# A change to a kernel

A Trainium2 kernel in raw Bass. Each change is traced through the code before it is run; then its result is given, and at the end why.

## The inputs

From the reference program:

~~~python
kernel_name = 'mk_gnn_resnorm_d4_gnn_r32_0ad430'
~~~

The reference program's inputs, by name, type and shape:

~~~text
x: float32 [3125, 128]
src: int32 [53125]
dst: int32 [53125]
edge_attr_20: float32 [53125, 20]
edge_attr_64: float32 [53125, 64]
edge_weight: float32 [53125]
L0_gnn_eps: float32 [4]
L0_gnn_W1: float32 [4, 32, 128]
L0_gnn_b1: float32 [4, 32]
L0_gnn_g1: float32 [4, 32]
L0_gnn_bt1: float32 [4, 32]
L0_gnn_W2: float32 [4, 32, 32]
L0_gnn_b2: float32 [4, 32]
L0_gnn_g2: float32 [4, 32]
L0_gnn_bt2: float32 [4, 32]
L0_gnn_W3: float32 [4, 128, 32]
L0_gnn_b3: float32 [4, 128]
L1_gnn_W1: float32 [128, 320]
L1_gnn_b1: float32 [128]
L1_gnn_W2: float32 [128, 128]
L1_gnn_b2: float32 [128]
L1_gnn_U1: float32 [128, 256]
L1_gnn_c1: float32 [128]
L1_gnn_U2: float32 [128, 128]
L1_gnn_c2: float32 [128]
L2_gnn_W1: float32 [3, 128, 256]
L2_gnn_W2: float32 [3, 256, 128]
L2_gnn_gamma: float32 [3, 256]
L2_gnn_beta: float32 [3, 256]
L2_gnn_t: float32 [3]
L3_gnn_W_in: float32 [128, 128]
L3_gnn_b_in: float32 [128]
L3_gnn_W_f: float32 [128, 20]
L3_gnn_b_f: float32 [128]
L3_gnn_W_out: float32 [128, 128]
L3_gnn_b_out: float32 [128]
~~~

## The kernel

This version passes the check below. Parts that the changes do not touch are left out, as marked.

~~~python
import numpy as np
import concourse.bass as bass
import concourse.mybir as mybir
from contextlib import ExitStack
F32, BF16, F16 = mybir.dt.float32, mybir.dt.bfloat16, mybir.dt.float16
I32, I16 = mybir.dt.int32, mybir.dt.int16
ALU = mybir.AluOpType
ACT = mybir.ActivationFunctionType
AX = mybir.AxisListType
N = 3125
E = 53125
D = 128
P = 125
NT = N // P
NC = E // P
# ... lines 16 to 21 stand in the diff
ACT_P = [0, 2, 4]
DVE_P = [1, 3, 5, 6]
GL, GH = 4, 32
FE, FR = 64, 20
ROW = 24
ONE_C, RCUT_C, DST_C, SRC_C = 20, 21, 22, 23
AL, AH = 3, 256
EPS_MSG = 1e-7
EPS_BN = 1e-5
EPS_LN = 1e-5
BAND = 64.0
REACH = 70.0
LOG2 = float(np.log(2.0))
R_ADJ, R_DST, R_SRC, R_BAND = 0, 3, 6, 9
NR = 10
class Steps:
    def __init__(self, eng, sem, base=0, apart=False):
        self.eng, self.sem, self.base, self.n, self.apart = eng, sem, base, 0, apart
    def __call__(self, ins):
        self.n += 1
        ins.then_inc(self.sem, 1)
# ... lines 43 to 47 left out
        self.region, self.at, self.end = region, at, end or region.shape[1]
    def __call__(self, rows, cols, dt=F32):
# ... lines 50 to 54 left out
def build(nc, a, out):
    ctx = ExitStack()
    with ctx, nc.allow_non_contiguous_dma(reason="small columns"):
        used, held = {}, []
        def sem(name):
            used[name] = used.get(name, 0) + 1
            held.append(nc.alloc_semaphore(f"{name}_{used[name]}"))
            return held[-1]
# ... lines 63 to 67 left out
        adj_all = ctx.enter_context(nc.sbuf_tensor("adj", [P, NT * N + 1], F16))
        adj = adj_all[:, 0:NT * N].rearrange("p (s n) -> p s n", n=N)
        work = ctx.enter_context(nc.sbuf_tensor("work", [128, 4 * N], F32))
        small = ctx.enter_context(nc.sbuf_tensor("small", [128, 1256], F32))
        ranges = ctx.enter_context(nc.sbuf_tensor("ranges", [1, NR * NT], I32))
        ident = ctx.enter_context(nc.sbuf_tensor("ident", [128, 128], F32))
        ps = ctx.enter_context(nc.psum_tensor("ps", [128, 8, 512], F32))
        T = [work[:, k * N:(k + 1) * N] for k in range(4)]
        p_rows = nc.dram_tensor("p_rows", (N, D), F32, kind="Internal").ap()
        h_rows = nc.dram_tensor("h_rows", (N, D), F32, kind="Internal").ap()
        edge_rows = nc.dram_tensor("edge_rows", (E, ROW), F32, kind="Internal").ap()
        deg_row = nc.dram_tensor("deg_row", (1, N), F32, kind="Internal").ap()
        x_kept = nc.dram_tensor("x_kept", (D, N), F32, kind="Internal").ap()
        G = dict(nc=nc, adj_words=adj_all[:, :].bitcast(F32), a=a, out=out, sem=sem, adj=adj, work=work, small=small, ranges=ranges, ident=ident,
# ... lines 82 to 95 left out
def load_range(eng, ranges, row, w, hi):
    return [eng.value_load(ranges[0:1, bass.ds(w + NT * (row + k), 1)], min_val=lo, max_val=top)
            for k, (lo, top) in enumerate(((0, NC), (1, hi), (0, 1 << 20)))]
def prepare(G, keep):
    nc, a, sem, work, ranges, ident, ps = (G[k] for k in ("nc", "a", "sem", "work", "ranges", "ident", "ps"))
# ... lines 101 to 104 left out
    cmm, tile_lo, chunk_id, chunk_rev = w_(CR, 2 * CJ), w_(CR, NT), w_(CR, CJ), w_(CR, CJ)
    hit, hit2, keys, keym = w_(CR, NT * CJ), w_(CR, NT * CJ), w_(CR, 2 * NT), w_(CR, 2 * NT)
    table, tmp, fix, whole = w_(1, NR * NT), w_(1, NT), w_(1, NT), w_(1, NT, I32)
# ... lines 108 to 110 left out
    before, ones = w_(P, P, BF16), w_(P, P, BF16)
    hot = w_(P, NC, BF16)
    s_load, s_const, s_v = sem("indices_loaded"), sem("constants_ready"), sem("vector_step")
    s_keys, s_keym, s_hot, s_rank = sem("keys_ready"), sem("keys_reduced"), sem("bin_hot"), sem("bin_ranked")
    s_p = sem("pool_step")
    with nc.Block() as block:
        @block.sync
        def _(eng):
            eng.dma_start(raw_s, a["src_cols"][:, :]).then_inc(s_load, 16)
            eng.dma_start(raw_d, a["dst_cols"][:, :]).then_inc(s_load, 16)
            eng.dma_start(raw_r, a["weight_cols"][:, :]).then_inc(s_load, 16)
            eng.dma_start(rows_i, a["dst"].rearrange("(r c) -> r c", r=CR)).then_inc(s_load, 16)
        @block.gpsimd
        def _(eng):
# ... lines 125 to 132 left out
            eng.affine_select(out=ident[:, :], in_=ident[:, :], compare_op=ALU.not_equal, fill=1.0, base=0,
                              pattern=[[-1, 128]], channel_multiplier=1).then_inc(s_const, 1)
            eng.affine_select(out=before, in_=before, compare_op=ALU.is_gt, fill=0.0, base=0,
                              pattern=[[1, P]], channel_multiplier=-1).then_inc(s_const, 1)
# ... lines 137 to 139 left out
        def _(eng):
            eng.wait_ge(s_const, 6)
            with eng.Fori(0, NT) as h:
                eng.wait_ge(s_hot, h + 1)
                eng.matmul(ps[0:P, 0, 0:NC], before, hot, start=True, stop=True)
                eng.matmul(ps[0:P, 1, 0:NC], ones, hot, start=True, stop=True).then_inc(s_rank, 1)
        @block.vector
        def _(eng):
            step = Steps(eng, s_v)
            eng.wait_ge(s_load, 64)
            eng.wait_ge(s_const, 6)
# ... lines 151 to 177 left out
            eng.tensor_reduce(keys[:, NT:2 * NT], g3, axis=AX.X, op=ALU.max).then_inc(s_keys, 1)
# ... lines 179 to 187 left out
            with eng.Fori(0, NT) as h:
                inner = Steps(eng, s_v, h * 6 + at)
                eng.tensor_scalar(hot, hi, bin_id[:, bass.ds(h, 1)], None, ALU.is_equal).then_inc(s_hot, 1)
                eng.wait_ge(s_rank, h + 1)
                rank, total = ps[0:P, 0, 0:NC], ps[0:P, 1, 0:NC]
# ... lines 193 to 200 left out
            step(eng.tensor_scalar(whole_b, pos_f, 1.0 / P, None, ALU.mult))
            step(eng.tensor_copy(hi, whole_b))
            step(eng.tensor_scalar(fixb, hi, float(P), None, ALU.mult))
            step(eng.tensor_tensor(fixb, fixb, pos_f, ALU.is_gt))
            step(eng.tensor_tensor(hi, hi, fixb, ALU.subtract))
            step(eng.tensor_scalar(fixb, hi, float(P), float(P), ALU.mult, ALU.add))
            step(eng.tensor_tensor(fixb, fixb, pos_f, ALU.is_le))
            step(eng.tensor_tensor(hi, hi, fixb, ALU.add))
            step(eng.tensor_scalar(fixb, hi, -float(P), None, ALU.mult))
            step(eng.tensor_tensor(fixb, pos_f, fixb, ALU.add))
            step(eng.tensor_scalar(fixb, fixb, float(NC), None, ALU.mult))
            step(eng.tensor_tensor(pos_f, fixb, hi, ALU.add))
            def row(k):
                return table[:, k * NT:(k + 1) * NT]
            def ceil_div(out, x, size):
                step(eng.tensor_scalar(whole, x, 1.0 / size, None, ALU.mult))
                step(eng.tensor_copy(out, whole))
                step(eng.tensor_scalar(fix, out, float(size), None, ALU.mult))
                step(eng.tensor_tensor(fix, fix, x, ALU.is_lt))
                step(eng.tensor_tensor(out, out, fix, ALU.add))
                step(eng.tensor_scalar(fix, out, float(size), float(-size), ALU.mult, ALU.add))
                step(eng.tensor_tensor(fix, fix, x, ALU.is_ge))
                step(eng.tensor_tensor(out, out, fix, ALU.subtract))
# ... lines 224 to 233 stand in the diff
            start = row(R_ADJ)
            step(eng.tensor_scalar(start, keym[0:1, 0:NT], -1.0, float(NC), ALU.mult, ALU.add))
            step(eng.tensor_scalar(start, start, float(NC - 3), None, ALU.min))
            step(eng.tensor_scalar(tmp, start, 3.0, None, ALU.add))
            step(eng.tensor_tensor(tmp, keym[0:1, NT:2 * NT], tmp, ALU.max))
# ... lines 239 to 250 stand in the diff
                                                ("nc", "a", "sem", "work", "ranges", "ident", "ps", "adj"))
    small, edge_rows = G["small"], G["edge_rows"]
    src_f, dst_f, pos_f, meta = (keep[k] for k in ("src_f", "dst_f", "pos_f", "meta"))
    w_ = Words(work, 0, 6400)
    iota16 = w_(P, N, I16)
    src_hot, dst_hot = [w_(P, N, BF16) for _ in range(2)], [w_(P, P, BF16) for _ in range(2)]
    counts, zero16, ident16 = w_(P, N, F16), small[:, 0:63].bitcast(BF16)[0:P, 0:P], small[:, 64:127].bitcast(F16)[0:P, 0:P]
    s_ = Words(small, 128)
    pay = [s_(P, ROW) for _ in range(U)]
    idx = [s_(P, 1, I32) for _ in range(U)]
    s_iota, s_const = sem("iota_ready"), sem("constants_ready")
    s_hot, s_free = [sem("hots_ready") for _ in range(2)], [sem("hots_free") for _ in range(2)]
    s_tile, s_even, s_odd = sem("tile_counted"), sem("even_pieces_copied"), sem("odd_pieces_copied")
    s_tr, s_trs, s_trv = sem("blocks_transposed"), sem("blocks_stored_scalar"), sem("blocks_stored_vector")
# ... lines 265 to 269 left out
    def block_store(w, g):
        n = len(groups[g])
        return (adj[:, groups[g][0]:groups[g][-1] + 1, bass.ds(w * P, P)],
                banks[g % 2][0:P, 0:128 * n].rearrange("p (b q) -> p b q", q=128)[:, :, 0:P])
    with nc.Block() as block:
        @block.sync
        def _(eng):
            def fill(q, first):
                for k in range(U):
                    if not first:
                        eng.wait_ge(s_sc[k], q * 16)
                    eng.dma_start(pay[k][:, 0:FR], a["edge_attr_20"][bass.ds((q * U + k) * P, P), :]).then_inc(s_attr[k], 16)
# ... lines 282 to 298 left out
        def _(eng):
            def place(q, k, first):
# ... lines 301 to 305 left out
                eng.activation(idx[k], pos_f[:, bass.ds(q * U + k, 1)], ACT.Copy).then_inc(s_pay[k], 1)
            for k in range(U):
                place(0, k, True)
            def tile(w, rows):
# ... lines 310 to 312 left out
                eng.wait_ge(s_tile, w + 1)
                for j in ACT_P:
                    _, c0, cw = PIECES[j]
                    ins = eng.activation(counts[:, c0:c0 + cw], ps[0:P, j, 0:cw], ACT.Copy)
                ins.then_inc(s_even, 1)
                for i, g in enumerate((0, 2)):
                    eng.wait_ge(s_tr, w * 4 + g + 1)
                    eng.activation(*block_store(w, g), ACT.Copy).then_inc(s_trs, 1)
# ... lines 321 to 325 left out
        def _(eng):
            eng.memset(zero16, 0.0).then_inc(s_const, 1)
            eng.tensor_copy(ident16, ident[0:P, 0:P]).then_inc(s_const, 1)
            eng.wait_ge(s_iota, 1)
            with eng.Fori(0, NT) as w:
                start, count, before = load_range(eng, ranges, R_ADJ, w, (NC + 2) // 2)
                with eng.Fori(0, count) as i:
                    c, t = nc.s_assert_within(start + i * 2, 0, NC - 1), before + i
                    for k in range(2):
# ... lines 335 to 337 left out
                        eng.tensor_scalar(src_hot[k], iota16, src_f[:, bass.ds(c + k, 1)], None,
                                          ALU.is_equal).then_inc(s_hot[k], 1)
                eng.wait_ge(s_tile, w + 1)
                for j in DVE_P:
                    _, c0, cw = PIECES[j]
                    ins = eng.tensor_copy(counts[:, c0:c0 + cw], ps[0:P, j, 0:cw])
# ... lines 344 to 379 left out
def gin(G):
    nc, a, sem, small, ident, ps, adj, T, deg_row = (
        G[k] for k in ("nc", "a", "sem", "small", "ident", "ps", "adj", "T", "deg_row"))
    s_ = Words(small)
# ... lines 384 to 389 left out
    stats, mv, sd, scale, shift, tmp = s_(GH, 6 * NP), s_(GH, 2), s_(GH, 1), s_(GH, 1), s_(GH, 1), s_(GH, 1)
    epsc = s_(GH, 1)
    YW = 3 * GH + 2
# ... lines 393 to 395 left out
    X, S, zb, h = T[1], T[2], T[3][0:GH, :], T[2][0:GH, :]
    halves = [(0, 0, 16), (1, 16, NT)]
    s_load, s_merge, s_v, s_a = sem("weights_loaded"), sem("merge_ready"), sem("vector_step"), sem("scalar_step")
# ... lines 399 to 402 left out
    s_zb, s_var, s_sd, s_aff, s_h = ([sem(f"{n}{i}") for i in (1, 2)] for n in
                                     ("biased", "variance", "deviation", "affine", "hidden"))
# ... lines 405 to 407 left out
        def _(eng):
            for dst, src in ((T[0], a["x"]), (w1, a["gin_w1"]), (w2, a["gin_w2"]), (w3, a["gin_w3"]),
                             (b3, a["gin_b3"]),
                             (eps, a["gin_eps"].rearrange("(o l) -> o l", o=1).to_broadcast([D, GL]))):
                eng.dma_start(dst, src).then_inc(s_load, 16)
            for i, name in enumerate(("b1", "g1", "bt1", "b2", "g2", "bt2")):
                eng.dma_start(vec[:, i * GL:(i + 1) * GL], a["gin_" + name]).then_inc(s_load, 16)
# ... lines 415 to 540 left out
def layernorm(G, save_degree=False):
    nc, sem, small, ps, T, deg_row = (G[k] for k in ("nc", "sem", "small", "ps", "T", "deg_row"))
    s_ = Words(small)
    ones, epsc = s_(D, D), s_(D, 1)
    z, d, sq = T[1], T[2], T[3]
    s_const, s_z, s_mean, s_d, s_sq = (sem(n) for n in ("constants_ready", "residual_added", "mean_ready",
                                                        "centred", "squared"))
# ... lines 548 to 550 left out
        def _(eng):
            if save_degree:
                eng.dma_start(deg_row[:, :], T[2][3 * GH:3 * GH + 1, :]).then_inc(s_deg, 16)
                eng.wait_ge(s_deg, 16)
# ... lines 555 to 571 left out
        def _(eng):
            eng.wait_ge(s_const, 1)
            for j, c0, cw in PIECES:
                eng.wait_ge(s_z, j + 1)
                eng.matmul(ps[:, j, 0:cw], ones, z[:, c0:c0 + cw], start=True, stop=True).then_inc(s_mean, 1)
            for j, c0, cw in PIECES:
                eng.wait_ge(s_sq, j + 1)
                eng.matmul(ps[:, j, 0:cw], ones, sq[:, c0:c0 + cw], start=True, stop=True).then_inc(s_var, 1)
        @block.scalar
        def _(eng):
            for j, c0, cw in PIECES:
                eng.wait_ge(s_d, j + 1)
                eng.activation(sq[:, c0:c0 + cw], d[:, c0:c0 + cw], ACT.Square).then_inc(s_sq, 1)
            eng.wait_ge(s_const, 1)
            for j, c0, cw in PIECES:
                eng.wait_ge(s_var, j + 1)
                eng.activation(sq[:, c0:c0 + cw], ps[:, j, 0:cw], ACT.Sqrt, bias=epsc).then_inc(s_sd, 1)
def edge_mlp(G):
    nc, a, sem, work, small, ranges, ident, ps, T, p_rows, deg_row = (
        G[k] for k in ("nc", "a", "sem", "work", "small", "ranges", "ident", "ps", "T", "p_rows", "deg_row"))
    x, R = T[0], T[2]
# ... lines 593 to 599 left out
    hots = r_(P, U * P)
    hot = [hots[:, k * P:(k + 1) * P] for k in range(U)]
    dst_i = hots[:, 0:NC].bitcast(I32)
    tile_lo, iota, b1 = r_(P, NT), r_(P, P), r_(P, D)
    idx = [r_(P, 1, I32) for _ in range(U)]
    s_ = Words(small)
    attr = [s_(FE, P) for _ in range(U)]
    w1e, zero = s_(FE, D), s_(1, D)
    hot_t = [s_(P, P) for _ in range(3)] + [r_(P, P) for _ in range(U - 3)]
    groups = [(g, range(4 * g, min(NT, 4 * g + 4))) for g in range((NT + 3) // 4)]
    s_load, s_const, s_v = sem("weights_loaded"), sem("constants_ready"), sem("vector_step")
    s_rows, s_p, s_q, s_prow = sem("rows_ready"), sem("p_read_out"), sem("q_read_out"), sem("p_rows_written")
    s_idx, s_g, s_attr = sem("index_ready"), [sem("row_gathered") for _ in range(U)], [sem("attributes") for _ in range(U)]
    s_hot, s_tr, s_ht = sem("hot_ready"), sem("hot_transposed"), sem("hot_t_ready")
    s_pre, s_sum, s_relu, s_agg = sem("products_ready"), sem("preactivation"), sem("relu_ready"), sem("edges_summed")
    s_tile, s_ev = sem("tile_summed"), sem("tile_read_out")
    SUM = ps[:, 7, 0:P]
    def units(eng, body, begin=None, end=None):
        with eng.Fori(0, NT) as w:
            start, count, before = load_range(eng, ranges, R_DST, w, NC // U)
            if begin:
                begin(w)
            with eng.Fori(0, count) as u:
                body(w, nc.s_assert_within(start + u * U, 0, NC - U), before + u)
            if end:
                end(w)
# ... lines 626 to 637 left out
            def body(w, c, q):
                for k in range(U):
                    eng.wait_ge(s_pre, q * U + k + 1)
                    eng.dma_start(attr[k], a["edge_attr_64"][:, bass.ds((c + k) * P, P)]).then_inc(s_attr[k], 16)
# ... lines 642 to 650 left out
            def body(w, c, q):
                for k in range(U):
                    eng.wait_ge(s_agg, q * U + k + 1)
                    eng.tensor_copy(idx[k], src_i[:, bass.ds(c + k, 1)]).then_inc(s_idx, 1)
                    eng.wait_ge(s_idx, q * U + k + 1)
                    eng.nop(nofuse=True)
                    eng.indirect_dma_start(rows[k], None, p_rows[:, :],
                                           bass.IndirectOffsetOnAxis(ap=idx[k], axis=0)).then_inc(s_g[k], 16)
# ... lines 659 to 671 left out
            def body(w, c, q):
                for k in range(U):
                    eng.wait_ge(s_agg, q * U + k + 1)
                    eng.tensor_scalar(hot[k], iota, tile_lo[:, bass.ds(w, 1)], dst_f[:, bass.ds(c + k, 1)],
                                      ALU.add, ALU.is_equal).then_inc(s_hot, 1)
                for k in range(U):
                    eng.wait_ge(s_pre, q * U + k + 1 + U)
                    eng.wait_ge(s_g[k], q * 16 + 16)
                    eng.tensor_tensor(rows[k], ps[0:P, k, 0:D], rows[k], ALU.add).then_inc(s_sum, 1)
# ... lines 681 to 687 left out
                def transposed(k):
                    eng.wait_ge(s_tr, q * U + k + 1)
                    eng.activation(hot_t[k], ps[0:P, 5 + k % 2, 0:P], ACT.Copy).then_inc(s_ht, 1)
# ... lines 691 to 703 left out
            def end(w):
                eng.wait_ge(s_tile, w + 1)
                eng.activation(R[:, bass.ds(w * P, P)], SUM, ACT.Copy).then_inc(s_ev, 1)
# ... lines 707 to 726 left out
            def begin(w):
                eng.wait_ge(s_ev, w + 1)
                eng.nop(nofuse=True)
                eng.matmul(SUM, zero, zero[:, 0:P], start=True, stop=False, skip_group_check=True)
            def body(w, c, q):
                def transpose(k):
                    eng.wait_ge(s_hot, q * U + k + 1)
                    if k >= 2:
                        eng.wait_ge(s_ht, q * U + k - 1)
                    eng.transpose(ps[0:P, 5 + k % 2, 0:P], hot[k], ident[0:P, 0:P]).then_inc(s_tr, 1)
# ... lines 737 to 742 left out
                def total(k):
                    eng.wait_ge(s_relu, q * U + k + 1)
                    eng.matmul(SUM, rows[k], hot[k], start=False, stop=False, skip_group_check=True).then_inc(s_agg, 1)
# ... lines 746 to 760 left out
            def end(w):
                eng.matmul(SUM, zero, zero[:, 0:P], start=False, stop=True, skip_group_check=True).then_inc(s_tile, 1)
# ... lines 763 to 767 left out
    s_load, s_m, s_mo = sem("weights_loaded"), sem("messages_ready"), sem("messages_read_out")
    s_u, s_uo, s_o = sem("hidden_ready"), sem("hidden_read_out"), sem("update_ready")
    with nc.Block() as block:
        @block.sync
        def _(eng):
            for dst, src in ((w2, a["mlp_w2"]), (u1a, a["mlp_u1a"]), (u1b, a["mlp_u1b"]), (u2, a["mlp_u2"]),
                             (b2, a["mlp_b2"].rearrange("(o c) -> o c", o=1)), (deg, deg_row),
                             (c1, a["mlp_c1"].rearrange("(c o) -> c o", o=1)),
                             (c2, a["mlp_c2"].rearrange("(c o) -> c o", o=1))):
                eng.dma_start(dst, src).then_inc(s_load, 16)
# ... lines 778 to 791 left out
        def _(eng):
            for j, c0, cw in PIECES:
                eng.wait_ge(s_m, j + 1)
                eng.tensor_copy(agg[:, c0:c0 + cw], ps[:, j, 0:cw]).then_inc(s_mo, 1)
            for j, c0, cw in PIECES:
                eng.wait_ge(s_o, j + 1)
                eng.tensor_scalar(out[:, c0:c0 + cw], ps[:, j, 0:cw], c2, None, ALU.add)
        @block.scalar
        def _(eng):
            for j, c0, cw in PIECES:
                eng.wait_ge(s_u, j + 1)
                eng.activation(R[:, c0:c0 + cw], ps[:, j, 0:cw], ACT.Relu, bias=c1).then_inc(s_uo, 1)
def genconv(G):
    nc, a, sem, small, ranges, ident, ps, adj, T, x_kept = (
        G[k] for k in ("nc", "a", "sem", "small", "ranges", "ident", "ps", "adj", "T", "x_kept"))
# ... lines 807 to 809 left out
    s_ = Words(small)
# ... lines 811 to 818 left out
    stats, mv, sd, scale, shift, tmp, epsc = (s_(D, n) for n in (6 * NP, 2, 1, 2, 2, 1, 1))
# ... lines 820 to 823 left out
    s_z, s_e, s_m, s_f = sem("exponents_ready"), sem("exp_ready"), sem("message_ready"), sem("weighted_ready")
    s_tr, s_hi, s_rest, s_mid, s_parts = (sem(n) for n in ("transposed", "high_ready", "rest_ready", "middle_ready",
                                                           "parts_ready"))
    s_used, s_sum, s_dena, s_denv = (sem(n) for n in ("parts_used", "piece_summed", "den_by_scalar", "den_by_vector"))
    s_inv, s_num, s_agg, s_h = sem("den_step"), sem("sums_combined"), sem("aggregate_step"), sem("node_input_ready")
# ... lines 829 to 835 left out
    def tiles(eng, body, middle=None):
# ... lines 837 to 846 left out
    with nc.Block() as block:
# ... lines 848 to 861 left out
        def _(eng):
            with eng.Fori(0, AL) as l:
                eng.wait_ge(s_spread, l + 1)
                eng.nop(nofuse=True)
                eng.partition_all_reduce(top, spread, D, bass.bass_isa.ReduceOp.max).then_inc(s_top, 1)
# ... lines 867 to 977 left out
        def _(eng):
            with eng.Fori(0, AL) as l:
# ... lines 980 to 982 left out
                with eng.Fori(0, count) as b:
                    r = before + b
                    def exponential(q, s, k, first):
                        n = r * (2 * NT) + q * NT + s
                        eng.wait_ge(s_z, r * 4 + (2 if first else 4))
                        eng.wait_ge(s_tr, n + (2 if first else 1))
                        eng.activation(e[k], tile_cols(z, s), ACT.Exp).then_inc(s_e, 1)
# ... lines 990 to 997 left out
                    for q in range(2):
                        exponential(q, 0, 0, True)
                        exponential(q, 1, 1, False)
                        def body(s, k, first, last):
                            high(q, s, k, first)
                            if not last and not (isinstance(s, int) and s >= 23):
                                exponential(q, s + 2, k, False)
                        tiles(eng, body)
                        if q == 0:
                            for j in ACT_P:
                                _, c0, cw = PIECES[j]
                                eng.wait_ge(s_sum, r * (2 * NP) + j + 2)
                                eng.activation(den[:, c0:c0 + cw], ps[:, j, 0:cw], ACT.Copy).then_inc(s_dena, 1)
                for k in range(2):
                    for j, c0, cw in PIECES:
                        eng.wait_ge(s_h1, l * (2 * NP) + k * NP + j + 1)
                        eng.activation(h1[k][:, c0:c0 + cw], ps[:, j, 0:cw], ACT.Copy).then_inc(s_h1o, 1)
                    eng.wait_ge(s_var, l * 2 + k + 1)
                    eng.activation(sd, mv[:, 1:2], ACT.Sqrt, bias=epsc).then_inc(s_sd, 1)
                for j, c0, cw in PIECES:
                    for k in range(2):
                        if j == 0:
                            eng.wait_ge(s_aff, l * 2 + k + 1)
                        eng.activation(h1[k][:, c0:c0 + cw], h1[k][:, c0:c0 + cw], ACT.Relu,
                                       bias=shift[:, k:k + 1], scale=scale[:, k:k + 1]).then_inc(s_r1, 1)
# ... lines 1023 to 1027 left out
        def _(eng):
            for s, n in ((s_xa, 1), (s_xv, 1), (s_num, 1), (s_tr, 2), (s_used, 1), (s_sum, 1), (s_parts, 1), (s_fin, 1)):
                for _ in range(n):
                    eng.nop(nofuse=True).then_inc(s, 1)
            with eng.Fori(0, AL) as l:
                eng.wait_ge(s_band, l + 1)
                eng.nop(nofuse=True)
                count, before = bands(eng, l)
# ... lines 1036 to 1038 left out
                with eng.Fori(0, count) as b:
                    r = before + b
                    for q in range(2):
                        def transpose(s, k):
                            n = r * (2 * NT) + q * NT + s
                            eng.wait_ge(s_e, n + 1) if q == 0 else eng.wait_ge(s_f, r * NT + s + 1)
                            eng.wait_ge(s_parts, n + 1)
                            eng.transpose(MISC, e[k], ident[:, :]).then_inc(s_tr, 1)
                        def products(s, k, first, last):
                            n = r * (2 * NT) + q * NT + s
                            eng.wait_ge(s_parts, n + 2)
                            for i in range(3):
                                for j, c0, cw in PIECES:
# ... lines 1052 to 1058 left out
                                    if isinstance(s, int):
                                        cols = adj[:, s, c0:c0 + cw]
                                    else:
                                        cols = adj[:, bass.ds(s, 1), c0:c0 + cw].rearrange("p o c -> p (o c)")
                                    ins = eng.matmul(ps[:, j, 0:cw], parts[k][:, i * D:(i + 1) * D], cols,
                                                     start=first and i == 0, stop=last and i == 2,
                                                     skip_group_check=True)
                                    if last and i == 2:
                                        ins.then_inc(s_sum, 1)
                            if not last:
                                ins.then_inc(s_used, 1)
                        transpose(0, 0)
                        def both(s, k, first, last):
                            if not last:
                                transpose(s + 1, 1 - k)
                            products(s, k, first, last)
                        tiles(eng, both)
                for k in range(2):
                    for j, c0, cw in PIECES:
                        if k == 0:
                            eng.wait_ge(s_h, l * NP + j + 1)
# ... lines 1080 to 1086 left out
                for j, c0, cw in PIECES:
                    eng.wait_ge(s_r1, l * (2 * NP) + 2 * j + 2)
                    eng.matmul(ps[:, j, 0:cw], w2[:, 0, :], h1[0][:, c0:c0 + cw], start=True, stop=False)
                    eng.matmul(ps[:, j, 0:cw], w2[:, 1, :], h1[1][:, c0:c0 + cw], start=False,
                               stop=True).then_inc(s_x, 1)
                eng.wait_ge(s_xa, (l + 1) * len(ACT_P) + 1)
                eng.wait_ge(s_xv, (l + 1) * len(DVE_P) + 1)
                eng.nop(nofuse=True).then_inc(s_fin, 1)
def interaction(G):
    nc, a, sem, work, small, ranges, ident, ps, T, adj = (
# ... lines 1097 to 1147 stand in the diff
                eng.dma_start(h_view[:, tiles[0]:tiles[-1] + 1, :],
                              stage[g][:, 0:len(tiles) * D].rearrange("p (s c) -> p s c", c=D)).then_inc(s_hrow, 16)
            eng.wait_ge(s_hrow, 16 * len(groups))
# ... lines 1151 to 1174 stand in the diff
                eng.tensor_tensor(stage[g][:, 0:n * D].rearrange("p (s c) -> p s c", c=D),
                                  ps[0:P, g % 4, 0:n * D].rearrange("p (s c) -> p s c", c=D),
# ... lines 1177 to 1249 stand in the diff
                for i, s in enumerate(tiles):
                    ins = eng.matmul(ps[0:P, g % 4, i * D:(i + 1) * D], x[:, s * P:(s + 1) * P], w_in,
# ... lines 1252 to 1303 stand in the diff
            for j, c0, cw in PIECES:
                eng.matmul(ps[:, j, 0:cw], w_out, S[:, c0:c0 + cw], start=True, stop=True).then_inc(s_o, 1)
# ... lines 1306 to 1326 stand in the diff
    s_out = sem("stored")
    with nc.Block() as block:
        @block.sync
        def _(eng):
            eng.dma_start(out[:, :], T[0]).then_inc(s_out, 16)
            eng.wait_ge(s_out, 16)
def layout(inputs):
    i = {k: np.asarray(v) for k, v in inputs.items()}
    cols = lambda v: v.reshape(NC, P).T
    r = dict(x=i["x"].T, dst=i["dst"], src_cols=cols(i["src"]), dst_cols=cols(i["dst"]),
             weight_cols=cols(i["edge_weight"]), edge_attr_20=i["edge_attr_20"], edge_attr_64=i["edge_attr_64"].T,
# ... lines 1338 to 1344 left out
    r.update(mlp_w1a=w1[:D], mlp_w1b=w1[D:2 * D], mlp_w1e=w1[2 * D:], mlp_b1=i["L1_gnn_b1"],
             mlp_w2=i["L1_gnn_W2"].T, mlp_b2=i["L1_gnn_b2"], mlp_u1a=u1[:D], mlp_u1b=u1[D:],
             mlp_c1=i["L1_gnn_c1"], mlp_u2=i["L1_gnn_U2"].T, mlp_c2=i["L1_gnn_c2"])
    gb = np.stack([i["L2_gnn_gamma"].reshape(AL, 2, D), i["L2_gnn_beta"].reshape(AL, 2, D)], axis=1)
    r.update(agg_w1=i["L2_gnn_W1"].transpose(1, 0, 2).reshape(D, AL * AH),
             agg_w2=i["L2_gnn_W2"].reshape(AL * 2, D, D).transpose(1, 0, 2),
             agg_vec=gb.transpose(3, 0, 1, 2).reshape(D, AL * 4), agg_t=i["L2_gnn_t"])
    r.update(int_w_in=i["L3_gnn_W_in"].T, int_b_in=i["L3_gnn_b_in"], int_w_f=i["L3_gnn_W_f"].T,
             int_b_f=i["L3_gnn_b_f"], int_w_out=i["L3_gnn_W_out"].T, int_b_out=i["L3_gnn_b_out"])
# ... lines 1354 to 1365 left out
~~~

## The check

Each version is built for the chip and then run in the instruction-level simulator with its race detector on. The run must end, and the outputs must be finite and agree with the reference within bounds. A version can fail by a data race, a semaphore race, a deadlock, NaN or inf, wrong values, a read of memory that it has not written, or a refusal by the build. The simulator fills memory that was never written with NaN and refuses most reads of bytes that still belong to an earlier tile.

## Change 1, to the kernel above

~~~diff
--- before.py
+++ after.py
@@ -16,6 +16,9 @@
 CR = 85
 CJ = NC // CR
 U = 5
+UH = 3
+US = 2 * UH
+STEPS = (NC + US - 1) // US
 PW = 450
 PIECES = [(j, j * PW, min(PW, N - j * PW)) for j in range((N + PW - 1) // PW)]
 NP = len(PIECES)
@@ -224,10 +227,10 @@
             def steps_before(k):
                 step(eng.tensor_tensor_scan(row(k + 2), row(k + 1), zeros[0:1, 0:NT], 0.0, ALU.add, ALU.add))
                 step(eng.tensor_tensor(row(k + 2), row(k + 2), row(k + 1), ALU.subtract))
-            def steps_of_u(k, start):
-                ceil_div(row(k + 1), tmp, U)
-                step(eng.tensor_scalar(row(k + 1), row(k + 1), 1.0, None, ALU.max))
-                step(eng.tensor_scalar(row(k), row(k + 1), -float(U), float(NC), ALU.mult, ALU.add))
+            def steps_of(k, start, size, least):
+                ceil_div(row(k + 1), tmp, size)
+                step(eng.tensor_scalar(row(k + 1), row(k + 1), float(least), None, ALU.max))
+                step(eng.tensor_scalar(row(k), row(k + 1), -float(size), float(-(-NC // size) * size), ALU.mult, ALU.add))
                 step(eng.tensor_tensor(row(k), row(k), start, ALU.min))
                 steps_before(k)
             eng.wait_ge(s_keym, 1)
@@ -239,12 +242,12 @@
             step(eng.tensor_tensor(tmp, tmp, start, ALU.subtract))
             ceil_div(row(R_ADJ + 1), tmp, 2)
             steps_before(R_ADJ)
-            steps_of_u(R_DST, start)
+            steps_of(R_DST, start, U, 1)
             step(eng.tensor_scalar(tmp, bins[0:1, 0:NT], float(1 - P), None, ALU.add))
             ceil_div(row(R_BAND), tmp, P)
             ceil_div(tmp, bins[0:1, 1:NT + 1], P)
             step(eng.tensor_tensor(tmp, tmp, row(R_BAND), ALU.subtract))
-            steps_of_u(R_SRC, row(R_BAND))
+            steps_of(R_SRC, row(R_BAND), US, 2)
             eng.tensor_copy(ranges[:, :], table)
 def adjacency(G, keep):
     nc, a, sem, work, ranges, ident, ps, adj = (G[k] for k in
@@ -1097,51 +1100,60 @@
         G[k] for k in ("nc", "a", "sem", "work", "small", "ranges", "ident", "ps", "T", "adj"))
     h_rows, edge_rows = G["h_rows"], G["edge_rows"]
     x, S = T[0], T[2]
+    S_late = work[:, 2 * N - P:3 * N]
+    HALVES = range(2)
     free = Words(G["adj_words"])
-    rows_t = free(P, NC * ROW)
+    rows_t = free(P, (NC + 1) * ROW)
     row3 = rows_t.rearrange("p (c f) -> p c f", f=ROW)
-    dst_i = free(P, NC, I32)
+    dst_i = free(P, NC + 1, I32)
     groups = [(g, range(4 * g, min(NT, 4 * g + 4))) for g in range((NT + 3) // 4)]
     stage = [free(P, 4 * D) for _ in groups]
-    gathered, sp, hot = ([free(P, n) for _ in range(U)] for n in (D, D, P))
-    attr_t = [free(FR + 1, P) for _ in range(U)]
-    attr, rel = free(P, U * ROW), free(P, U)
-    iota, tile_lo, idx = free(P, P), free(P, NT), [free(P, 1, I32) for _ in range(U)]
-    b_in, zero = free(P, D), free(1, D)
+    gathered, pre, soft, msg, hot = ([free(P, UH * n) for _ in HALVES] for n in (D, D, D, D, P))
+    attr_t = [free(UH * ROW, P) for _ in HALVES]
+    attr, rel = free(P, US * ROW), free(P, US)
+    iota, tile_lo, idx = free(P, P), free(P, NT), [free(P, UH, I32) for _ in HALVES]
+    b_in, zero, w_f = free(P, D), free(1, D), free(UH * ROW, UH * D)
     s_ = Words(small)
-    w_in, w_out, b_out, w_f = s_(D, D), s_(D, D), s_(D, 1), s_(FR + 1, D)
+    w_in, w_out, b_out = s_(D, D), s_(D, D), s_(D, 1)
     LOADS = 5
     cuts = [i * (NC // LOADS) for i in range(LOADS + 1)]
     s_load, s_const, s_er, s_dst = sem("weights_loaded"), sem("constants_ready"), sem("edge_rows_loaded"), sem("dst_ready")
-    s_rows, s_h, s_hrow = sem("rows_ready"), sem("h_read_out"), sem("h_rows_written")
-    s_idx, s_g = sem("index_ready"), [sem("row_gathered") for _ in range(U)]
-    s_st, s_rel, s_hot, s_tr, s_at = sem("attributes_staged"), sem("places_ready"), sem("hot_ready"), sem("transposed"), sem("attributes_ready")
-    s_pre, s_exp, s_min, s_ln = sem("filter_product"), sem("exp_ready"), sem("exp_bounded"), sem("log_ready")
-    s_sp, s_msg, s_agg, s_half = sem("softplus_ready"), sem("message_ready"), sem("edges_summed"), sem("half_ready")
-    E_MAX = float(np.exp(40.0))
+    s_rows, s_h, s_hrow, s_wz = sem("rows_ready"), sem("h_read_out"), sem("h_rows_written"), sem("weights_zeroed")
+    s_st, s_rel, s_hot, s_agg = sem("attributes_staged"), sem("places_ready"), sem("hots_ready"), sem("edges_summed")
+    s_idx, s_g, s_tr, s_at, s_prod, s_pre, s_min, s_exp, s_ln, s_soft, s_msg = (
+        [sem(f"{n}_{h}") for h in "ab"] for n in (
+            "index_ready", "rows_gathered", "transposed", "attributes_ready", "filter_product", "filter_read_out",
+            "bounded", "exp_ready", "log_ready", "softplus_ready", "message_ready"))
+    s_half, s_tile, s_ev = sem("half_ready"), sem("tile_summed"), sem("tile_read_out")
+    A_MAX = 40.0
     half = s_(D, 1)
-    s_tile, s_ev = sem("tile_summed"), sem("tile_read_out")
-    SUM = ps[:, 7, 0:P]
-    def units(eng, body, begin=None, end=None):
+    SUM, PROD, TRANS = ps[:, 7, 0:P], [ps[0:P, h, 0:UH * D] for h in HALVES], [ps[0:UH * ROW, 2 + h, 0:P] for h in HALVES]
+    WEIGHTS = 16 * (4 + 2 * UH)
+    def units(eng, body, first=None):
         with eng.Fori(0, NT) as w:
-            start, count, before = load_range(eng, ranges, R_SRC, w, NC // U)
-            if begin:
-                begin(w)
-            with eng.Fori(0, count) as u:
-                body(w, nc.s_assert_within(start + u * U, 0, NC - U), before + u)
-            if end:
-                end(w)
+            start, count, before = load_range(eng, ranges, R_SRC, w, STEPS)
+            if first:
+                first(w, nc.s_assert_within(start, 0, NC + 1 - US), before)
+            with eng.Fori(1 if first else 0, count) as u:
+                body(w, nc.s_assert_within(start + u * US, 0, NC + 1 - US), before + u)
+        _, count, before = load_range(eng, ranges, R_SRC, NT - 1, STEPS)
+        return before + count
     with nc.Block() as block:
         @block.sync
         def _(eng):
-            for dst, src in ((w_in, a["int_w_in"]), (w_out, a["int_w_out"]), (w_f[0:FR, :], a["int_w_f"]),
-                             (w_f[FR:FR + 1, :], a["int_b_f"].rearrange("(o c) -> o c", o=1)),
+            for dst, src in ((w_in, a["int_w_in"]), (w_out, a["int_w_out"]),
                              (b_out, a["int_b_out"].rearrange("(c o) -> c o", o=1)),
                              (b_in, a["int_b_in"].rearrange("(o c) -> o c", o=1).to_broadcast([P, D]))):
                 eng.dma_start(dst, src).then_inc(s_load, 16)
             er = edge_rows.rearrange("(p c) f -> p (c f)", p=P)
             for c0, c1 in zip(cuts, cuts[1:]):
                 eng.dma_start(rows_t[:, c0 * ROW:c1 * ROW], er[:, c0 * ROW:c1 * ROW]).then_inc(s_er, 16)
+            eng.wait_ge(s_wz, 1)
+            for k in range(UH):
+                cols = w_f[:, k * D:(k + 1) * D]
+                eng.dma_start(cols[k * ROW:k * ROW + FR, :], a["int_w_f"]).then_inc(s_load, 16)
+                eng.dma_start(cols[k * ROW + FR:k * ROW + FR + 1, :],
+                              a["int_b_f"].rearrange("(o c) -> o c", o=1)).then_inc(s_load, 16)
             h_view = h_rows.rearrange("(s p) c -> p s c", p=P)
             for g, tiles in groups:
                 eng.wait_ge(s_h, g + 1)
@@ -1151,24 +1163,36 @@
         @block.gpsimd
         def _(eng):
             imprecise = dict(allow_small_or_imprecise_dtypes=True)
+            eng.memset(w_f, 0.0).then_inc(s_wz, 1)
             eng.iota(tile_lo, pattern=[[P, NT]], base=0, channel_multiplier=0, **imprecise).then_inc(s_const, 1)
             eng.iota(iota, pattern=[[1, P]], base=0, channel_multiplier=0, **imprecise).then_inc(s_const, 1)
             eng.memset(zero, 0.0).then_inc(s_const, 1)
+            for h in HALVES:
+                eng.memset(gathered[h], 0.0)
+                eng.memset(pre[h], 0.0)
+                eng.memset(soft[h], 0.0)
+            eng.memset(attr, 0.0)
+            eng.memset(rel, 0.0).then_inc(s_const, 1)
             eng.wait_ge(s_dst, 1)
             eng.wait_ge(s_hrow, 16 * len(groups))
             def body(w, c, q):
-                for k in range(U):
-                    eng.wait_ge(s_msg, q * U + k + 1)
-                    eng.tensor_copy(idx[k], dst_i[:, bass.ds(c + k, 1)]).then_inc(s_idx, 1)
-                    eng.wait_ge(s_idx, q * U + k + 1)
+                for h in HALVES:
+                    eng.wait_ge(s_msg[h], q + 1)
                     eng.nop(nofuse=True)
-                    eng.indirect_dma_start(gathered[k], None, h_rows[:, :],
-                                           bass.IndirectOffsetOnAxis(ap=idx[k], axis=0)).then_inc(s_g[k], 16)
+                    eng.tensor_copy(idx[h], dst_i[:, bass.ds(c + h * UH, UH)]).then_inc(s_idx[h], 1)
+                    eng.wait_ge(s_idx[h], q + 1)
+                    eng.nop(nofuse=True)
+                    for k in range(UH):
+                        eng.indirect_dma_start(gathered[h][:, k * D:(k + 1) * D], None, h_rows[:, :],
+                                               bass.IndirectOffsetOnAxis(ap=idx[h][:, k:k + 1], axis=0)
+                                               ).then_inc(s_g[h], 16)
             units(eng, body)
         @block.vector
         def _(eng):
             eng.memset(half, 0.5).then_inc(s_half, 1)
-            eng.wait_ge(s_load, 96)
+            eng.memset(row3[:, NC:NC + 1, 0:SRC_C], 0.0)
+            eng.memset(row3[:, NC:NC + 1, SRC_C:ROW], -1.0)
+            eng.wait_ge(s_load, WEIGHTS)
             for g, tiles in groups:
                 n = len(tiles)
                 eng.wait_ge(s_rows, g + 1)
@@ -1177,73 +1201,65 @@
                                   b_in.unsqueeze(1).to_broadcast([P, n, D]), ALU.add).then_inc(s_h, 1)
             eng.wait_ge(s_er, 16 * LOADS)
             eng.tensor_copy(dst_i, row3[:, :, DST_C]).then_inc(s_dst, 1)
-            eng.wait_ge(s_const, 3)
+            eng.wait_ge(s_const, 4)
+            at3 = attr.rearrange("p (c f) -> p c f", f=ROW)
+            def hots(q):
+                eng.wait_ge(s_agg, q + 1)
+                for k in range(US):
+                    ins = eng.tensor_scalar(hot[k // UH][:, k % UH * P:(k % UH + 1) * P], iota, rel[:, k:k + 1],
+                                            at3[:, k, RCUT_C:RCUT_C + 1], ALU.is_equal, ALU.mult)
+                ins.then_inc(s_hot, 1)
+            def message(q, h):
+                eng.wait_ge(s_ln[h], q + 1)
+                eng.scalar_tensor_tensor(soft[h], pre[h], -LOG2, soft[h], ALU.add, ALU.max).then_inc(s_soft[h], 1)
+                eng.wait_ge(s_soft[h], q + 1)
+                eng.wait_ge(s_g[h], (q + 1) * (16 * UH))
+                eng.tensor_tensor(msg[h], soft[h], gathered[h], ALU.mult).then_inc(s_msg[h], 1)
             def body(w, c, q):
-                eng.wait_ge(s_tr, q * U + 1)
-                eng.tensor_copy(attr, row3[:, bass.ds(c, U), :].rearrange("p c f -> p (c f)")).then_inc(s_st, 1)
+                hots(q)
+                for h in HALVES:
+                    eng.wait_ge(s_tr[h], q + 1)
+                eng.nop(nofuse=True)
+                eng.tensor_copy(attr, row3[:, bass.ds(c, US), :].rearrange("p c f -> p (c f)")).then_inc(s_st, 1)
                 eng.wait_ge(s_st, q + 1)
-                at3 = attr.rearrange("p (c f) -> p c f", f=ROW)
                 eng.tensor_scalar(rel, at3[:, :, SRC_C], tile_lo[:, bass.ds(w, 1)], None, ALU.subtract).then_inc(s_rel, 1)
+                for h in HALVES:
+                    eng.wait_ge(s_tr[h], q + 2)
+                    eng.tensor_copy(attr_t[h], TRANS[h]).then_inc(s_at[h], 1)
+                for h in HALVES:
+                    message(q, h)
+                for h in HALVES:
+                    eng.wait_ge(s_pre[h], q + 2)
+                    eng.tensor_scalar(soft[h], pre[h], A_MAX, None, ALU.min).then_inc(s_min[h], 1)
                 eng.wait_ge(s_rel, q + 1)
-                for k in range(U):
-                    eng.wait_ge(s_agg, q * U + k + 1)
-                    eng.tensor_scalar(hot[k], iota, rel[:, k:k + 1], at3[:, k, RCUT_C:RCUT_C + 1],
-                                      ALU.is_equal, ALU.mult).then_inc(s_hot, 1)
-                def bound(k):
-                    eng.wait_ge(s_exp, q * U + k + 1)
-                    eng.tensor_scalar(sp[k], sp[k], E_MAX, None, ALU.min).then_inc(s_min, 1)
-                def message(k):
-                    eng.wait_ge(s_ln, q * U + k + 1)
-                    eng.scalar_tensor_tensor(sp[k], ps[0:P, k, 0:D], -LOG2, sp[k], ALU.add, ALU.max).then_inc(s_sp, 1)
-                    eng.wait_ge(s_sp, q * U + k + 1)
-                    eng.wait_ge(s_g[k], q * 16 + 16)
-                    eng.tensor_tensor(sp[k], sp[k], gathered[k], ALU.mult).then_inc(s_msg, 1)
-                bound(0)
-                bound(1)
-                message(0)
-                bound(2)
-                message(1)
-                bound(3)
-                message(2)
-                bound(4)
-                message(3)
-                message(4)
-            units(eng, body)
+            q = units(eng, body)
+            hots(q)
+            for h in HALVES:
+                message(q, h)
         @block.scalar
         def _(eng):
             eng.wait_ge(s_half, 1)
-            def body(w, c, q):
-                def transposed(k):
-                    eng.wait_ge(s_tr, (q + 1) * U + k + 1)
-                    eng.activation(attr_t[k], ps[0:FR + 1, 5 + k % 2, 0:P], ACT.Copy).then_inc(s_at, 1)
-                def exponential(k):
-                    eng.wait_ge(s_pre, q * U + k + 1)
-                    eng.activation(sp[k], ps[0:P, k, 0:D], ACT.Exp).then_inc(s_exp, 1)
-                def log(k):
-                    eng.wait_ge(s_min, q * U + k + 1)
-                    eng.activation(sp[k], sp[k], ACT.Ln, bias=half[0:P, :], scale=0.5).then_inc(s_ln, 1)
-                transposed(0)
-                transposed(1)
-                transposed(2)
-                exponential(0)
-                transposed(3)
-                exponential(1)
-                log(0)
-                transposed(4)
-                exponential(2)
-                log(1)
-                exponential(3)
-                log(2)
-                exponential(4)
-                log(3)
-                log(4)
-            def end(w):
+            def evacuate(w):
                 eng.wait_ge(s_tile, w + 1)
-                eng.activation(S[:, bass.ds(w * P, P)], SUM, ACT.Copy).then_inc(s_ev, 1)
-            units(eng, body, end=end)
+                eng.activation(S_late[:, bass.ds(w * P, P)], SUM, ACT.Copy).then_inc(s_ev, 1)
+            def body(w, c, q, first=False):
+                for h in HALVES:
+                    eng.wait_ge(s_prod[h], q + 1)
+                    eng.wait_ge(s_soft[h], q + 1)
+                    eng.activation(pre[h], PROD[h], ACT.Copy).then_inc(s_pre[h], 1)
+                for h in HALVES:
+                    eng.wait_ge(s_min[h], q + 1)
+                    eng.activation(soft[h], soft[h], ACT.Exp).then_inc(s_exp[h], 1)
+                if first:
+                    evacuate(w)
+                for h in HALVES:
+                    eng.wait_ge(s_exp[h], q + 1)
+                    eng.activation(soft[h], soft[h], ACT.Ln, bias=half[0:P, :], scale=0.5).then_inc(s_ln[h], 1)
+            units(eng, body, lambda w, c, q: body(w, c, q, True))
+            evacuate(NT)
         @block.tensor
         def _(eng):
-            eng.wait_ge(s_load, 96)
+            eng.wait_ge(s_load, WEIGHTS)
             for g, tiles in groups:
                 if g >= 4:
                     eng.wait_ge(s_h, g - 3)
@@ -1252,52 +1268,48 @@
                                      start=True, stop=True)
                 ins.then_inc(s_rows, 1)
             eng.wait_ge(s_h, len(groups))
-            eng.wait_ge(s_const, 3)
-            for _ in range(U):
-                for s in (s_agg, s_tr):
-                    eng.nop(nofuse=True).then_inc(s, 1)
-            eng.nop(nofuse=True).then_inc(s_ev, 1)
-            def begin(w):
+            eng.wait_ge(s_const, 4)
+            for s in [s_agg] + s_tr + s_pre + s_ln:
+                eng.nop(nofuse=True).then_inc(s, 1)
+            for s in s_g:
+                eng.nop(nofuse=True).then_inc(s, 16 * UH)
+            def opened():
+                eng.matmul(SUM, zero, zero[:, 0:P], start=True, stop=False, skip_group_check=True)
+            def closed():
+                eng.matmul(SUM, zero, zero[:, 0:P], start=False, stop=True, skip_group_check=True).then_inc(s_tile, 1)
+            def front(q):
+                eng.wait_ge(s_st, q + 1)
+                for h in HALVES:
+                    eng.transpose(TRANS[h], attr[:, h * UH * ROW:(h + 1) * UH * ROW], ident[0:P, 0:P]).then_inc(s_tr[h], 1)
+                for h in HALVES:
+                    eng.wait_ge(s_at[h], q + 1)
+                    eng.wait_ge(s_pre[h], q + 1)
+                    eng.matmul(PROD[h], attr_t[h], w_f, start=True, stop=True).then_inc(s_prod[h], 1)
+            def totals(q):
+                eng.wait_ge(s_hot, q + 1)
+                for h in HALVES:
+                    eng.wait_ge(s_msg[h], q + 1)
+                    for k in range(UH):
+                        ins = eng.matmul(SUM, msg[h][:, k * D:(k + 1) * D], hot[h][:, k * P:(k + 1) * P],
+                                         start=False, stop=False, skip_group_check=True)
+                ins.then_inc(s_agg, 1)
+            def first(w, c, q):
+                front(q)
+                totals(q)
+                closed()
                 eng.wait_ge(s_ev, w + 1)
                 eng.nop(nofuse=True)
-                eng.matmul(SUM, zero, zero[:, 0:P], start=True, stop=False, skip_group_check=True)
+                opened()
             def body(w, c, q):
-                def transpose(k):
-                    if k == 0:
-                        eng.wait_ge(s_st, q + 1)
-                    if k >= 2:
-                        eng.wait_ge(s_at, q * U + k - 1)
-                    eng.transpose(ps[0:FR + 1, 5 + k % 2, 0:P], attr[:, k * ROW:k * ROW + FR + 1],
-                                  ident[0:P, 0:P]).then_inc(s_tr, 1)
-                def product(k):
-                    eng.wait_ge(s_at, q * U + k + 1)
-                    eng.matmul(ps[0:P, k, 0:D], attr_t[k], w_f, start=True, stop=True).then_inc(s_pre, 1)
-                def total(k):
-                    eng.wait_ge(s_hot, q * U + k + 1)
-                    eng.wait_ge(s_msg, q * U + k + 1 + U)
-                    eng.matmul(SUM, sp[k], hot[k], start=False, stop=False, skip_group_check=True).then_inc(s_agg, 1)
-                transpose(0)
-                transpose(1)
-                product(0)
-                transpose(2)
-                product(1)
-                transpose(3)
-                product(2)
-                total(0)
-                transpose(4)
-                product(3)
-                total(1)
-                product(4)
-                total(2)
-                total(3)
-                total(4)
-            for _ in range(U):
-                eng.nop(nofuse=True).then_inc(s_msg, 1)
-            units(eng, body, begin,
-                  lambda w: eng.matmul(SUM, zero, zero[:, 0:P], start=False, stop=True,
-                                       skip_group_check=True).then_inc(s_tile, 1))
-    s_o, s_e, s_m, s_l, s_b = (sem(n) for n in ("output_product", "exp_ready", "exp_bounded", "log_ready", "bias_ready"))
-    b_low = s_(D, 1)
+                front(q)
+                totals(q)
+            opened()
+            q = units(eng, body, first)
+            totals(q)
+            closed()
+    s_o, s_e, s_m, s_l, s_b = (sem(n) for n in ("output_product", "exp_ready", "product_bounded", "log_ready",
+                                                "bias_ready"))
+    b_low, e = s_(D, 1), T[1]
     with nc.Block() as block:
         @block.tensor
         def _(eng):
@@ -1306,21 +1318,21 @@
         @block.scalar
         def _(eng):
             for j, c0, cw in PIECES:
+                eng.wait_ge(s_m, j + 1)
+                eng.activation(e[:, c0:c0 + cw], e[:, c0:c0 + cw], ACT.Exp).then_inc(s_e, 1)
+            for j, c0, cw in PIECES:
+                eng.wait_ge(s_e, j + 1)
+                eng.activation(e[:, c0:c0 + cw], e[:, c0:c0 + cw], ACT.Ln, bias=half, scale=0.5).then_inc(s_l, 1)
+        @block.vector
+        def _(eng):
+            eng.tensor_scalar(b_low, b_out, -LOG2, None, ALU.add).then_inc(s_b, 1)
+            for j, c0, cw in PIECES:
                 eng.wait_ge(s_o, j + 1)
-                eng.activation(T[1][:, c0:c0 + cw], ps[:, j, 0:cw], ACT.Exp, bias=b_out).then_inc(s_e, 1)
-            for j, c0, cw in PIECES:
-                eng.wait_ge(s_m, j + 1)
-                eng.activation(T[1][:, c0:c0 + cw], T[1][:, c0:c0 + cw], ACT.Ln, bias=half, scale=0.5).then_inc(s_l, 1)
-        @block.vector
-        def _(eng):
-            eng.tensor_scalar(b_low, b_out, -LOG2, None, ALU.add).then_inc(s_b, 1)
-            for j, c0, cw in PIECES:
-                eng.wait_ge(s_e, j + 1)
-                eng.tensor_scalar(T[1][:, c0:c0 + cw], T[1][:, c0:c0 + cw], E_MAX, None, ALU.min).then_inc(s_m, 1)
+                eng.tensor_scalar(e[:, c0:c0 + cw], ps[:, j, 0:cw], b_out, A_MAX, ALU.add, ALU.min).then_inc(s_m, 1)
             eng.wait_ge(s_b, 1)
             for j, c0, cw in PIECES:
                 eng.wait_ge(s_l, j + 1)
-                eng.scalar_tensor_tensor(T[1][:, c0:c0 + cw], ps[:, j, 0:cw], b_low, T[1][:, c0:c0 + cw],
+                eng.scalar_tensor_tensor(e[:, c0:c0 + cw], ps[:, j, 0:cw], b_low, e[:, c0:c0 + cw],
                                          ALU.add, ALU.max)
 def store(G):
     nc, sem, T, out = G["nc"], G["sem"], G["T"], G["out"]
~~~

### Trace

1. Hunks in order.
- Constants: `UH=3`, `US=6`, `STEPS=71`.
- `steps_of(k, start, size, least)`: the R_SRC rows use size 6, at least 2 steps, cap 426; R_DST keeps size 5.
- Buffers: `rows_t` and `dst_i` get column 425; per-half `gathered, pre, soft, msg, hot, attr_t, idx`; block-diagonal `w_f` [72, 384]; `S_late`; per-half semaphores; PROD in banks 0 and 1, TRANS in banks 2 and 3, SUM in bank 7.
- Sync: `w_f` blocks load after `s_wz`; `WEIGHTS = 160`.
- GpSimd: memsets, three gathers per half on `s_g[h]`.
- Vector: pad-column memsets, `hots`, `message`, `body`, tail.
- Scalar: `evacuate`, `body`.
- Tensor: priming nops, `front`, `totals`, `first`.
- Last block: the clamp moves before Exp.

2. Ranges. For R_DST the cap is ceil(425/5)·5 = 425, as before. For R_SRC, start ≤ 426 − 6·count, so the last `c` is at most 420 = `NC + 1 - US` and columns reach 425, the pad column. Count lies in 2..71, inside the bounds (1, STEPS). In range.

3. Loads. `s_load` takes 4 DMAs plus 2·3, 160 in all; both consumers wait for the full 160. The `w_f` blocks follow `wait_ge(s_wz, 1)`, which rides on the memset. Rows 21..23 of each block stay zero, so the RCUT, DST and SRC columns add nothing. Space is taken from `adj_words`, 39063 words per partition. The use is 10224 + 426 + 3584 (`stage`) + 3072 + 750 + 250 + 150 + 156 + 640 = 19252 words, far below.

4. Priming. The nops raise `s_agg, s_tr, s_pre, s_ln` by 1 and `s_g` by 48. The priming of `s_msg` and `s_ev` is removed. The GpSimd wait `s_msg[h] >= q+1` at q=0 is now met by `message(0, h)`, which needs `s_ln >= 1` and `s_g >= 48`, both primed. `s_ev >= w+1` at w=0 is met by `evacuate(0)`, which needs `s_tile >= 1` from `closed()` in `first`. Neither removal leaves a wait unmet.

5. Trip q=0 for progress. Vector: `hots(0)` gives `s_hot=1`, then `s_st=1`. Tensor transposes: `s_tr=2`. Vector copies `attr_t`: `s_at=1`. Tensor products: `s_prod=1`. Vector `message(0)`: `s_soft=1`, `s_msg=1`. Scalar copies `pre`: `s_pre=2`. Vector min: `s_min=1`. Tensor `totals(0)` has `s_hot` and `s_msg`: `s_agg=2`, `s_tile=1`. Scalar runs Exp, `evacuate(0)`, Ln: `s_ln=2`. GpSimd gathers: `s_g=96`. Trip 1 waits for `s_agg>=2`, `s_tr>=2`, `s_ln>=2`, `s_g>=96`, all reached. For the tail with Q steps in total, `hots(Q)` needs `s_agg>=Q+1` and `message(Q)` needs `s_g>=48(Q+1)`. Both arrive. `evacuate(NT)` needs `s_tile>=26`: 25 from `first` plus the final one. No cycle appears.

6. Tile alignment. `totals(q)` sums step q−1, so `first` of tile w finishes tile w−1. `evacuate(w)` writes `S_late[:, wP:]` = `work[2N + (w−1)P]`, which is tile w−1 of `S`. At w=0 it lands in the last 125 columns of T[1], which the last block overwrites as `e`. The dummy step uses `rel=0` and `attr=0`, so `hot` is multiplied by RCUT 0. Pad rows have SRC −1, so `rel<0` matches no iota value, and DST 0 is a valid row.

7. Buffer reuse across engines.
- `hot`: `hots(q)` waits `s_agg>=q+1`, which is `totals(q−1)` done.
- `attr_t`: the write at q follows `s_tr>=q+2`, a transpose issued after product q−1; the Trainium skill ("PSUM — Partial Sum Buffer") states that matmuls start and complete in program order.
- TRANS: the transpose at q waits for `s_st`, issued on vector after the `attr_t` copy of q−1, whose `s_at` the tensor engine already awaited.
- PROD: `s_pre>=q+1` guards the overwrite.
- `pre`: the scalar write waits `s_soft>=q+1`.
- `msg`: the write at q comes after `s_agg>=q+1` in `hots(q)`.
- `gathered`, `idx`: `s_msg>=q+1` implies that vector saw the full count of the previous gathers. Only one step per half is in flight, so the wait value on `s_g[h]` is always the full count.
- SUM: `opened()` waits for `s_ev`.
Each is closed by the wait named.

8. Same-engine reuse on vector in the loop.
- `rel` read by `hots(q)` follows `wait_ge(s_rel, q)` at the end of trip q−1.
- `attr` read for `rel` follows `s_st`.
- The min writes `soft[h]` after `message` read it. Its wait `s_pre>=q+2` proves only `s_soft`, not `s_msg`: a write after the read in `tensor_tensor(msg, soft, gathered)`.
- The `attr` copy overwrites what `hots(q)` reads as RCUT. The wait before it is `s_tr>=q+1`, which predates those hots, and `s_hot` is not awaited.
In the passing code the `attr` write at q also followed the hot reads of q−1, with waits on later work in between. Both are write-after-read on one FIFO engine; whether that alone counts as a hazard, the Trainium skill does not say. Possible faults, not proven.

9. The pad column. Vector issues
`eng.memset(row3[:, NC:NC + 1, 0:SRC_C], 0.0)` with no increment, which writes word 425·24+22 = 10222, the DST entry. Later `eng.tensor_copy(dst_i, row3[:, :, DST_C])` reads all 426 columns, including that word. Does anything order the write before the read? Between them stand `wait_ge(s_load)`, `s_rows`, `s_er`, and seven `tensor_tensor` adds that raise `s_h`. Vector itself never waits on `s_h`, but `wait_ge(s_rows, g+1)` for g=4 is met by matmuls that waited `s_h >= g-3 = 1`. That increment comes from a vector instruction issued after the memsets. The Trainium skill ("VectorE: DVE Perf Modes") warns that a same-engine read-after-write needs a semaphore or an intervening op; here both exist, through the chain `s_h` → `s_rows`. The suspicion closes on that chain.

10. GpSimd memsets. Seven memsets without increments precede `memset(rel).then_inc(s_const)`, the fourth increment, and readers wait for 4. Each Q7 core works through its own partitions in FIFO order, and completion needs all eight cores. The targets are disjoint. The first DMA into `gathered` follows `s_msg>=1`, itself after `s_const>=4`.

11. Semaphores. `s_g[h]` is primed by a tensor-engine nop with 48 and then raised by software-generated DMAs; in the passing code `s_g` was never primed. The Trainium skill ("DMA: Bandwidth & Descriptors") says a DMA semaphore should be dedicated and be 0 at first DMA use. Here it is 48 when the first `indirect_dma_start` is issued, and it has an engine incrementer besides. The increments are ordered: the DMA follows `s_msg>=1`, which follows `s_g>=48`. No wait is ambiguous, yet the stated rule is broken on every schedule. `s_pre` and `s_ln` get a nop, then scalar increments. The first `s_pre` follows `s_prod`, after the nops in tensor order, and the same holds for `s_ln`.

12. Operands. The transpose output is [72, 125] fp32 and the product is 384 ≤ 512 columns. The `w_f` offsets 24 and 48 are DMA destinations only. In the last block each vector op on `e` has one PSUM input and `s_o` precedes it; min(x+b, 40) before Exp equals the old bound.

13. Weighing. Counts, shapes and values hold, and no deadlock shows. The write-after-read pairs of step 8 are possible races. The primed `s_g` of step 11 breaks a stated rule with certainty, but how it shows is not stated: a refusal of a nop increment of 48 on a semaphore used by software DMAs is the likeliest form, and it would come before any race. The forecast is a refusal, with a pass as the close alternative.

Verdict before the run: the build refuses it (chance of passing: 40 in 100).

### Result

The version failed with a data race.

~~~text
RaceCondition: Single-core race (core 0)
WRITE(adj) without proper synchronization with prior op READ(adj) which is DVE instruction #3631, but this WRITE is only synchronized with DVE instructions through #3629.
Prior Instruction I-5353 : DVE TensorScalarPtr wait:S[edges_summed_2]>=R[DVE_tmp_5350] out=[dt.float32@adj_set+17306:[[39063, 125], [1, 125]]] in=[dt.float32@adj_set+18456:[[39063, 125], [1, 125]], dt.float32@adj_set+18450:[[39063, 125], [1, 1]], dt.float32@adj_set+18327:[[39063, 125], [1, 1]]] op0=AluOpType.is_equal reverse0=False op1=AluOpType.mult reverse1=False apply_transpose=False is_tensor_scalar_addr=False is_scalar_tensor_tensor=False is_tensor_tensor_scan=False negate_second_output=False 
Current Instruction I-5362 : DVE TensorCopy out=[dt.float32@adj_set+18306:[[39063, 125], [1, 144]]] in=[dt.float32@adj_set:R[DVE_tmp_5367][[39063, 125], [1, 144]]]  update:S[attributes_staged_1]++1
~~~

## Trying a fix

Step 8 named it: #3631 is `hots(q)` with k=0, reading RCUT at word 18327; the copy writes 18306 to 18449. A repair must order that copy after `s_hot`. Step 8's other pair, `message` and the min on `soft[h]`, needs `s_msg[h]` in the same way.

~~~diff
--- before.py
+++ after.py
@@ -1221,4 +1221,5 @@
                     eng.wait_ge(s_tr[h], q + 1)
                 eng.nop(nofuse=True)
+                eng.wait_ge(s_hot, q + 1)
                 eng.tensor_copy(attr, row3[:, bass.ds(c, US), :].rearrange("p c f -> p (c f)")).then_inc(s_st, 1)
                 eng.wait_ge(s_st, q + 1)
@@ -1231,4 +1232,5 @@
                 for h in HALVES:
                     eng.wait_ge(s_pre[h], q + 2)
+                    eng.wait_ge(s_msg[h], q + 1)
                     eng.tensor_scalar(soft[h], pre[h], A_MAX, None, ALU.min).then_inc(s_min[h], 1)
                 eng.wait_ge(s_rel, q + 1)
~~~

`s_hot` reaches q+1 only when the last of the six hot instructions completes, so `attr` and then `rel` are overwritten after every read. `s_msg[h]` reaches q+1 when the product has read `soft[h]`. Both increments are already issued earlier on vector, so neither wait can deadlock, and no count changes. The open risks are the primed `s_g` and a later hazard that the early stop hid; a pass is likelier. Chance of passing: 79 in 100.

The patched version stopped with an error in the simulator.

~~~text
RuntimeError: Attempt to update semaphore #114 rows_gathered_a_1 in software dma but it must start at 0 and instead its value is 48
~~~

### A second try, on top of the first

The first fault is gone and another that it hid now shows: `rows_gathered_a_1`, which is `s_g[0]`, holds 48 when the first gather updates it, and a software DMA must find 0. The 48 is `16 * UH` from the tensor engine's `for s in s_g` nops, the priming named in step 11. It exists only because `message(q, h)` waits for `(q + 1) * 48`, while before step q only the q earlier trips have gathered, 48 each. A repair must start `s_g` at 0; it can then wait for q·48: 0 for the dummy message, the full count of all earlier gathers afterwards, and 48 per trip in total at the tail. Lowering the wait and dropping both nops does this for both halves. The other primed semaphores, `s_agg`, `s_tr`, `s_pre` and `s_ln`, take no DMA increments, so they stay.

~~~diff
--- before.py
+++ after.py
@@ -1214,5 +1214,5 @@
                 eng.scalar_tensor_tensor(soft[h], pre[h], -LOG2, soft[h], ALU.add, ALU.max).then_inc(s_soft[h], 1)
                 eng.wait_ge(s_soft[h], q + 1)
-                eng.wait_ge(s_g[h], (q + 1) * (16 * UH))
+                eng.wait_ge(s_g[h], q * (16 * UH))
                 eng.tensor_tensor(msg[h], soft[h], gathered[h], ALU.mult).then_inc(s_msg[h], 1)
             def body(w, c, q):
@@ -1274,6 +1274,4 @@
             for s in [s_agg] + s_tr + s_pre + s_ln:
                 eng.nop(nofuse=True).then_inc(s, 1)
-            for s in s_g:
-                eng.nop(nofuse=True).then_inc(s, 16 * UH)
             def opened():
                 eng.matmul(SUM, zero, zero[:, 0:P], start=True, stop=False, skip_group_check=True)
~~~

The DMA semaphores now start at 0. The q=0 message needs no gather: it reads memset `gathered`, covered by `s_const`, and is held by `s_ln`. Later waits still ask for every gather issued, and the next ones follow `s_msg[h]`, so no uncounted increment can race. New is a wait for 0, which passes at once. The main risk is a hazard in later trips or wrong values that both early stops hid. Chance of passing: 80 in 100.

The patched version passed the check.

The pass confirms both cures: `attr` is rewritten after the hot reads, and the gather semaphores start at 0. The `s_msg[h]` wait was never tested without the others, so no run shows its need. By the code only half of it is needed, so the first try was wrong that both halves need it. `message(q, 1)` already waits for `s_soft[1]`, raised by a vector instruction issued after the read of `soft[0]`, so the wait on `s_msg[0]` adds nothing. After the read of `soft[1]` no other wait closes the pair before the min. The patched version was not run on a chip. The `s_hot` wait could equally stand before the `s_tr` waits.

## Why change 1 failed

The deciding rule comes from the first message: a write after a read on the vector engine counts as ordered only when it is synchronized with that read, through a wait or an explicit drain.

In the passing code, each `message(k)` waited on `s_sp`, raised by a vector instruction issued after all five hots, so the hot reads were closed before the next `attr` copy.

The second rule comes from the simulator and agrees with the Trainium skill ("DMA: Bandwidth & Descriptors"): a semaphore raised by software DMAs must be 0 at its first DMA use. The passing code never primed `s_g`.

Whether a chip is harmed by the race is open: the Trainium skill ("VectorE: DVE Perf Modes") measures stale same-engine reads after writes, which is another order of accesses.

The trace in hindsight. Step 8 found the pair, "`s_hot` is not awaited", then demoted it: "Possible faults, not proven", leaning on waits in the passing code "on later work in between". Those waits were the protection, and the change took them out by moving `hots` directly in front of the copy. For its other pair, step 8 looked only at the `s_pre` wait and missed that the `s_soft[1]` wait in `message(q, 1)` closes the pair for `soft[0]`; only `soft[1]` was open.

Step 11 was right that the priming breaks a rule. Step 13 was wrong about the form and the order: "a refusal of a nop increment of 48", which "would come before any race". The build accepted the nops, the race showed first, and with it mended the simulator refused the first software DMA on the primed semaphore. The patched version drops that priming and orders both pairs of step 8.

To carry over. When a software-pipelining change moves a buffer's reads directly in front of the same engine's overwrite of that buffer, check that an explicit drain stands between them, or a wait met by an increment on the last read or on a later compute instruction of that engine, directly or through another engine that waited for it; waits met by earlier work of another engine do not order the pair for the race detector. When it primes semaphores to skip a first step, leave out those that software DMAs raise, and lower their wait counts instead.
